# A change to a kernel

A Trainium2 kernel in raw Bass for eight cores. Each change is traced through the code before it is run; then its result is given, and at the end why.

## The inputs

From the reference program:

~~~python
kernel_name = 'mk_macaron_d1_jaxref_1024_28f417'
def setup_inputs(seed: int = 0):
    np.random.seed(seed)
    _w = jnp.asarray
    def _L0_attn_setup():
        import jax, jax.numpy as jnp
        import numpy as np
        D_MODEL = 1024
        NUM_HEADS = 16
        HEAD_DIM = D_MODEL // NUM_HEADS
        MAX_SEQ_LEN = 2048
        def _rope_tables(seq_len, head_dim):
            inv_freq = 1.0 / 10000.0 ** (jnp.arange(0, head_dim, 2, dtype=jnp.float32) / head_dim)
            pos = jnp.arange(seq_len, dtype=jnp.float32)
            freqs = jnp.einsum('i,j->ij', pos, inv_freq)
            return (jnp.cos(freqs), jnp.sin(freqs))
        def _apply_rope(x, cos_half, sin_half):
            x_even = x[..., ::2]
            x_odd = x[..., 1::2]
            rot_even = x_even * cos_half - x_odd * sin_half
            rot_odd = x_even * sin_half + x_odd * cos_half
            return jnp.stack([rot_even, rot_odd], axis=-1).reshape(x.shape)
        key = jax.random.key(seed)
        ks = jax.random.split(key, 9)
        B, S = (2, 2048)
        glorot = lambda k: jax.random.normal(k, (D_MODEL, D_MODEL), dtype=jnp.float32) * (1.0 / np.sqrt(D_MODEL))
        return {'x': jax.random.normal(ks[0], (B, S, D_MODEL), dtype=jnp.float32), 'wq': glorot(ks[1]), 'bq': jnp.zeros((D_MODEL,), jnp.float32), 'wk': glorot(ks[2]), 'bk': jnp.zeros((D_MODEL,), jnp.float32), 'wv': glorot(ks[3]), 'bv': jnp.zeros((D_MODEL,), jnp.float32), 'wo': glorot(ks[4]), 'bo': jnp.zeros((D_MODEL,), jnp.float32)}
    _L0_attn_in = _L0_attn_setup()
    def _L0_ffn_setup():
        import jax, jax.numpy as jnp
        import numpy as np
        NUM_EXPERTS = 8
        EXPERT_CAPACITY = 2.0
        DIM = 1024
        HIDDEN_DIM = 4096
        key = jax.random.key(seed)
        k_x, k_g, k_w1, k_w2 = jax.random.split(key, 4)
        n, t, d, f, e = (8, 1024, DIM, HIDDEN_DIM, NUM_EXPERTS)
        x = jax.random.normal(k_x, (n, t, d), dtype=jnp.float32)
        gate_w = jax.random.normal(k_g, (e, d), dtype=jnp.float32) * 0.02
        w1 = jax.random.normal(k_w1, (e, d, f), dtype=jnp.float32) * 0.02
        w2 = jax.random.normal(k_w2, (e, f, d), dtype=jnp.float32) * 0.02
        return {'x': x, 'gate_w': gate_w, 'w1': w1, 'w2': w2}
    _L0_ffn_in = _L0_ffn_setup()
    _d = {
        "L0_attn_x": _L0_attn_in["x"],
        "L0_attn_wq": _L0_attn_in["wq"],
        "L0_attn_bq": _L0_attn_in["bq"],
        "L0_attn_wk": _L0_attn_in["wk"],
        "L0_attn_bk": _L0_attn_in["bk"],
        "L0_attn_wv": _L0_attn_in["wv"],
        "L0_attn_bv": _L0_attn_in["bv"],
        "L0_attn_wo": _L0_attn_in["wo"],
        "L0_attn_bo": _L0_attn_in["bo"],
        "L0_ffn_gate_w": _L0_ffn_in["gate_w"],
        "L0_ffn_w1": _L0_ffn_in["w1"],
        "L0_ffn_w2": _L0_ffn_in["w2"],
    }
    _x0 = _d["L0_attn_x"]
    _d["L0_attn_x"] = jax.random.normal(jax.random.fold_in(jax.random.key(seed), 1), (8, 4096, 1024), dtype=_x0.dtype)
    del _x0
    return _d
~~~

## The kernel

This version passes the check below. Parts that the changes do not touch are left out, as marked.

~~~python
import numpy as np
from contextlib import ExitStack
from itertools import chain, count
import concourse.bass as bass
import concourse.mybir as mybir
from concourse.bass import IndirectOffsetOnAxis
from concourse.bass_utils import run_bass_kernel_spmd
F32 = mybir.dt.float32
BF16 = mybir.dt.bfloat16
U32 = mybir.dt.uint32
I32 = mybir.dt.int32
ALU = mybir.AluOpType
AF = mybir.ActivationFunctionType
AX = mybir.AxisListType.X
S_LEN, D, H, DH, E, FF = 4096, 1024, 16, 64, 8, 4096
NT = S_LEN // 128
NCORES = 8
CAP = 1024
SEARCH = 15
def host_consts():
    c = {}
    c["ident"] = np.eye(128, dtype=np.float32)
    c["identf"] = np.eye(128, dtype=np.float32)
    k2 = np.arange(128)
    same = k2[:, None] % 8 == k2[None, :] % 8
    c["blk"] = same.astype(np.float32)
    c["tri"] = (same & (k2[:, None] < k2[None, :])).astype(np.float32)
    c["iota128"] = np.broadcast_to(np.arange(128, dtype=np.float32), (128, 128)).copy()
    c["iota8"] = np.broadcast_to(np.arange(8, dtype=np.float32), (128, 8)).copy()
    masks = np.zeros((128, 4 * SEARCH), np.uint32)
    for it in range(SEARCH):
        for j in range(4):
            masks[:, 4 * it + j] = j << (28 - 2 * it)
    c["masks"] = masks
    tokval = np.zeros((128, NT, E, 2), np.float32)
    tokval[..., 0] = np.arange(NT)[None, :, None]
    tokval[..., 1] = np.arange(128)[:, None, None]
# ... lines 38 to 43 stand in the diff
    c["cos_t"] = np.cos(freqs).astype(np.float32)
    c["sin_t"] = np.sin(freqs).astype(np.float32)
    return c
CONST_SPECS = {
    "ident": ([128, 128], F32, BF16), "identf": ([128, 128], F32, F32),
    "blk": ([128, 128], F32, BF16), "tri": ([128, 128], F32, BF16),
# ... lines 50 to 55 stand in the diff
    "_ldx0": 128, "_ldx1": 128, "_ldx2": 128, "_ldx3": 128, "_xst0": 176, "_xst1": 176, "_xst2": 160,
    "_var": 32, "_sd": 32, "_xn": 32, "_trD": 32, "_trE": 32, "_gts": 32,
    "_sx": 1, "_ex": 1, "_pr": 1, "_prT": 1, "_cn": 15, "_ct": 15, "_rt": 1, "_of": 1, "_ps": 1, "_pT": 1,
    "_lA": 16, "_lM": 16, "_ls": 8, "_vals": 1, "_ga0": 128, "_ga1": 128, "_ga2": 128, "_ga3": 128, "_ga4": 128, "_ga5": 128, "_ga6": 128, "_ga7": 128,
    "_xiD": 8, "_xiE": 8, "_xt": 896,
    "_hp": 256, "_gel": 256, "_yp": 128, "_yev": 128,
    "_sca0": 512, "_sca1": 512, "_sca2": 512, "_sca3": 512,
    "_w1l0": 352, "_w1l1": 352, "_w1l2": 336, "_w1l3": 336, "_w1l4": 336, "_w1l5": 336,
    "_w2A": 1024, "_w2B": 1024,
}
ATTN_SEMS = (
    "_wq", "_wk", "_wv", "_wo", "_bl", "_xl0", "_xl1", "_xl2", "_cs0", "_cs1", "_xn", "_axD",
    "_axE0", "_axE1", "_axE2", "_axE3", "_axE4", "_axE5", "_rt", "_vone", "_rp", "_vr", "_xt0", "_xt1", "_qt0", "_qt1", "_kt0", "_kt1", "_ks0", "_ks1", "_vs0", "_vs1", "_kl0", "_kl1", "_vl0", "_vl1",
    "_qk", "_ex", "_pv", "_mk", "_oE", "_rS0", "_rS1", "_rc", "_rd0", "_rd1", "_bc", "_nm",
    "_xr0", "_xr1", "_x2v", "_xs0", "_xs1", "_n2", "_ns0", "_ns1", "_nt0", "_nt1", "_gs", "_st", "_sd", "_rb",
)
NP = 4
def pair_steps(c):
    return 4 * (c + 1)
def first_step(gp):
    c, p = gp // 8, gp % 8
    return 16 * c * (c + 1) + p * pair_steps(c)
def stream(c):
    ca, co = c + 1, c - 1
    if c == 7:
        yield from (("apply", 22, 0), ("stats", 23, 0), ("pause", 0, 0), ("root", 23, 0), ("gate", 22, 0),
                    ("apply", 23, 0), ("pause", 0, 0), ("pause", 0, 0), ("gate", 23, 0))
    if c < 7:
        for j in range(4):
            t = {0: 4 * co - 2, 3: 4 * co}.get(j, -1)
            for part in range(6):
# ... lines 87 to 162 left out
def build_program():
# ... lines 164 to 176 left out
    cdram["tokval"] = nc.dram_tensor("c_tokval", [128, NT * E * 2], F32, kind="ExternalInput").ap()
# ... lines 178 to 181 left out
    kT_d = nc.dram_tensor("kT_d", [8, 128, S_LEN], BF16, kind="Internal").ap()
    v_d = nc.dram_tensor("v_d", [8, 128, NT, 130], BF16, kind="Internal").ap()
# ... lines 184 to 186 left out
    def semaphores(stage, names):
        return {n: es.enter_context(nc.semaphore(stage + n)) for n in names}
    G = semaphores("", ("c_ld", "c_ldg", "wbf"))
    csb = {}
    for k, (sh, dt, sbdt) in CONST_SPECS.items():
        csb[k] = es.enter_context(nc.sbuf_tensor("s_" + k, sh, sbdt))
    csb["gateT"] = es.enter_context(nc.sbuf_tensor("s_gateT", [128, 64], BF16))
    def _(sync):
        for k, (sh, dt, sbdt) in CONST_SPECS.items():
            if sbdt == dt:
                sync.dma_start(out=csb[k][:], in_=cdram[k]).then_inc(G["c_ld"], 16)
    block.sync(_)
    def _(gp):
        for k, (sh, dt, sbdt) in CONST_SPECS.items():
            if sbdt != dt:
                gp.dma_start(out=csb[k][:], in_=cdram[k]).then_inc(G["c_ldg"], 16)
        gp.dma_start(out=csb["gateT"][:].rearrange("p (c e) -> p c e", c=8),
# ... lines 204 to 209 left out
    def emit_ffn(t, run, S, src, target, copy_in, fence, scored):
        ffn = ExitStack()
        sb = lambda name, sh, dt: ffn.enter_context(nc.sbuf_tensor(t + name, sh, dt))
        ps = lambda name, sh, dt: ffn.enter_context(nc.psum_tensor(t + name, sh, dt))
        at = {name: run * per_run for name, per_run in FFN_COUNTS.items()}
        def wait_stage(eng):
            for sem, value in fence:
                eng.wait_ge(sem, value)
# ... lines 218 to 233 left out
        vals4 = vals[:].rearrange("p (i e v) -> p i e v", i=NT, e=E)
# ... lines 235 to 237 left out
        xnb = [sbe(f"_xn{i}", [128, D], BF16) for i in range(3)]
# ... lines 239 to 243 left out
        mx = sbe("_mx", [128, NT], F32)
        sm = sbe("_sm", [128, NT], F32)
# ... lines 246 to 280 left out
        def _(sync):
            wait_stage(sync)
            for i in range(0 if scored else NT):
                if i >= 4:
                    sync.wait_ge(S["_xn"], at["_xn"] + i - 3)
# ... lines 286 to 289 left out
            for k in range(NT if scored else NT - 4, NT):
                sync.wait_ge(S["_xn"], at["_xn"] + k + 1)
# ... lines 292 to 304 left out
        def _(s):
            wait_stage(s)
            s.wait_ge(G["c_ld"], C_LD)
            for i in range(0 if scored else NT + 1):
                if i < NT:
                    s.wait_ge(S["_var"], at["_var"] + i + 1)
                    s.activation(out=sd[i % 2][:], in_=mv[i % 2][:, 1:2], func=AF.Sqrt, bias=csb["eps"][:]).then_inc(S["_sd"], 1)
                if i >= 1:
# ... lines 313 to 316 left out
                    s.copy(out=xnT[k % 2][:], in_=ln_tr[k % 2]).then_inc(S["_trE"], 1)
            s.activation(out=sd[0][:], in_=csb["eps"][:], func=AF.Exp)
            s.wait_ge(S["_sx"], at["_sx"] + 1)
            s.activation(out=prob[:], in_=prob[:], func=AF.Exp).then_inc(S["_ex"], 1)
        block.scalar(_)
        def _(v):
# ... lines 323 to 326 left out
            for i in range(0 if scored else NT + 1):
                if i < NT:
# ... lines 329 to 336 left out
                if i >= 1:
# ... lines 338 to 346 left out
                    v.drain().then_inc(S["_xn"], 1)
            if not scored:
                v.wait_ge(S["_gts"], at["_gts"] + NT)
            sc3 = (scores[:] if scored else score).rearrange("p (i e) -> p i e", e=E)
# ... lines 351 to 353 left out
            v.tensor_tensor(out=pr3, in0=sc3, in1=mx[:].unsqueeze(2).to_broadcast([128, NT, E]), op=ALU.subtract)
            v.drain().then_inc(S["_sx"], 1)
            v.wait_ge(S["_ex"], at["_ex"] + 1)
# ... lines 357 to 360 left out
            v.tensor_tensor(out=pr3, in0=pr3, in1=mx[:].unsqueeze(2).to_broadcast([128, NT, E]), op=ALU.mult)
# ... lines 362 to 364 left out
            v.tensor_copy(cand[:], csb["masks"][:, 0:4])
            for it in range(SEARCH):
# ... lines 367 to 371 left out
                step = csb["masks"][:, 4 * (it + 1):4 * (it + 2)] if it + 1 < SEARCH else csb["masks"][:, 0:1].to_broadcast([128, 4])
# ... lines 373 to 433 left out
        def _(tn):
# ... lines 435 to 437 left out
            for i in range(0 if scored else NT + 1):
                if i < NT:
                    tn.wait_ge(S["_xn"], at["_xn"] + i + 1)
                    if i >= 2:
                        tn.wait_ge(S["_trE"], at["_trE"] + i - 1)
                    for dc in range(8):
                        inst = tn.transpose(ln_tr[i % 2][:, dc * 128:(dc + 1) * 128], xnb[i % 3][:, dc * 128:(dc + 1) * 128], csb["ident"][:])
                    inst.then_inc(S["_trD"], 1)
                if i >= 1:
                    k = i - 1
                    tn.wait_ge(S["_trE"], at["_trE"] + k + 1)
                    for dc in range(8):
                        inst = tn.matmul(score[:, k * 8:(k + 1) * 8], xnT[k % 2][:, dc * 128:(dc + 1) * 128],
                                         csb["gateT"][:, dc * 8:(dc + 1) * 8], start=(dc == 0), stop=(dc == 7))
                    inst.then_inc(S["_gts"], 1)
            tn.wait_ge(S["_pr"], at["_pr"] + 1)
            for hi in range(2):
                inst = tn.transpose(tr_ps.ap()[:, hi * 128:(hi + 1) * 128], prob[:, hi * 128:(hi + 1) * 128], csb["identf"][:])
            inst.then_inc(S["_prT"], 1)
            for it in range(SEARCH):
                tn.wait_ge(S["_cn"], at["_cn"] + it + 1)
                tn.matmul(count, csb["blk"][:], cnt[:], start=True, stop=True).then_inc(S["_ct"], 1)
            tn.wait_ge(S["_rt"], at["_rt"] + 1)
            tn.matmul(offset[:, 0:4], csb["tri"][:], tot[:], start=True, stop=True)
            tn.matmul(offset[:, 4:8], csb["blk"][:], tot[:], start=True, stop=True).then_inc(S["_of"], 1)
            tn.wait_ge(S["_ps"], at["_ps"] + 1)
            for hi in range(2):
                inst = tn.transpose(tr_ps.ap()[:, hi * 128:(hi + 1) * 128], sgt[:, hi * 128:(hi + 1) * 128], csb["identf"][:])
            inst.then_inc(S["_pT"], 1)
        block.tensor(_)
        def _(gp):
            def load_w1(n):
                gp.dma_start(out=w1sb[n % 6][:], in_=w1[n]).then_inc(S[f"_w1l{n % 6}"], 16)
            def load_w2(half, e, k):
                gp.dma_start(out=w2sb[half][:, k * 2048:(k + 1) * 2048], in_=w2[16 * e + 8 * half + k]).then_inc(S["_w2A" if half == 0 else "_w2B"], 16)
            def gather(e):
                gp.wait_ge(S["_ls"], at["_ls"] + e + 1)
                if e == 1:
                    gp.wait_ge(S["_xiD"], at["_xiD"] + 8)
                elif e >= 2:
                    gp.wait_ge(S["_xt"], at["_xt"] + 128 * (e - 1))
                for j in range(8):
                    gp.indirect_dma_start(out=xin_st[:, j * D:(j + 1) * D], out_offset=None, in_=xn_sp,
                                          in_offset=IndirectOffsetOnAxis(ap=idx[e % 2][:, j:j + 1], axis=0)).then_inc(S[f"_ga{j}"], 16)
            def scatter(e, half, j):
                n = 16 * e + 8 * half + j
                gp.wait_ge(S["_yev"], at["_yev"] + n + 1)
                if half == 0 and j == 0:
                    if e >= 1:
                        for s4 in range(4):
                            gp.wait_ge(S[f"_sca{s4}"], at[f"_sca{s4}"] + 64 * e)
                    elif copy_in:
                        gp.wait_ge(S["_ini"], at["_ini"] + 128)
# ... lines 491 to 500 stand in the diff
            g1 = gp1[:].rearrange("p (i e) -> p i e", e=E)
            g2 = gp2[:].rearrange("p (i e) -> p i e", e=E)
            gp.tensor_scalar(out=gp1[:], in0=prob[:], scalar1=0.5, scalar2=None, op0=ALU.mult)
            gp.drain()
            gp.tensor_copy(vals4[:, :, :, 2], g1)
            gp.drain()
            gp.tensor_tensor(out=g2, in0=g1, in1=vals4[:, :, :, 2], op=ALU.subtract)
            gp.drain()
            gp.tensor_copy(vals4[:, :, :, 3], g2)
            gp.drain()
            gp.tensor_tensor(out=g1, in0=g2, in1=vals4[:, :, :, 3], op=ALU.subtract)
# ... lines 512 to 517 stand in the diff
            for e in range(E):
                for m in range(10):
                    gp.wait_ge(S["_hp"], at["_hp"] + 32 * e + 2 * m + 2)
                    load_w1(16 * e + m + 6)
                    if e == 0:
                        load_w2(m // 8, 0, m % 8)
                    elif m % 2 == 1:
                        load_w2(1, e, m // 2)
                    if copy_in and 1 <= e <= 4 and m % 2 == 0 and m < 8:
                        gp.dma_start(out=wbf[e - 1][:, m * 1024:(m + 2) * 1024],
                                     in_=wqkvo[("wq", "wk", "wv", "wo")[e - 1]][:, m * 1024:(m + 2) * 1024]).then_inc(G["wbf"], 16)
                    if m == 9 and e + 1 < E:
                        gather(e + 1)
                if e >= 1:
                    load_w2(1, e, 5)
                for half in range(2):
                    for j in range(8):
                        scatter(e, half, j)
                        if half == 0 and e == 0 and j < 6:
                            load_w2(1, 0, 2 + j)
                        elif half == 0 and e >= 1 and j < 2:
                            load_w2(1, e, 6 + j)
                        if half == 0 and j >= 2 and e + 1 < E:
                            load_w1(16 * (e + 1) + j - 2)
                        elif half == 1 and e + 1 < E:
                            load_w2(0, e + 1, j)
        block.gpsimd(_)
        def _(tn):
            def list_half(e, hf):
                tn.wait_ge(S["_lA"], at["_lA"] + 2 * e + hf + 1)
                hot = hotA0 if (e, hf) == (0, 1) else hotA
                for i16 in range(16):
                    i = 16 * hf + i16
                    inst = tn.matmul(listed, hot[:, i16 * 128:(i16 + 1) * 128], hotB[:, i * 40:(i + 1) * 40], start=(i == 0), stop=(i == NT - 1))
                inst.then_inc(S["_lM"], 1)
            def turn(j):
                for dc in range(8):
                    inst = tn.transpose(xi_tr[j % 2][:, dc * 128:(dc + 1) * 128], xin_st[:, j * D + dc * 128:j * D + (dc + 1) * 128], csb["ident"][:])
# ... lines 556 to 594 left out
        def _(s):
            def untangle(j):
                s.wait_ge(S["_xiD"], at["_xiD"] + j + 1)
                s.copy(out=xinT[:].rearrange("p (c t) -> p c t", c=8)[:, :, j * 128:(j + 1) * 128],
# ... lines 599 to 606 left out
        def _(v):
            def make_list(e):
# ... lines 609 to 611 left out
                v.tensor_tensor(out=hot8[:].rearrange("p (i j) -> p i j", j=8), in0=je.to_broadcast([128, NT, 8]),
                                in1=csb["iota8"][:].unsqueeze(1).to_broadcast([128, NT, 8]), op=ALU.is_equal)
# ... lines 614 to 616 left out
                v.tensor_tensor(out=hotB[:].rearrange("p (i v j) -> p i v j", v=5, j=8),
                                in0=hot8[:].rearrange("p (i j) -> p i j", j=8).unsqueeze(2).to_broadcast([128, NT, 5, 8]),
                                in1=vals4[:, :, e, :].unsqueeze(3).to_broadcast([128, NT, 5, 8]), op=ALU.mult)
                for hf in range(2):
# ... lines 621 to 623 left out
                    v.tensor_tensor(out=hot[:].rearrange("p (i q) -> p i q", q=128),
                                    in0=pe[:, 16 * hf:16 * hf + 16, :].to_broadcast([128, 16, 128]),
                                    in1=csb["iota128"][:].unsqueeze(1).to_broadcast([128, 16, 128]), op=ALU.is_equal)
# ... lines 627 to 657 left out
    def emit_attn(t, fence, weights_free):
        att = ExitStack()
        sb = lambda name, sh, dt: att.enter_context(nc.sbuf_tensor(t + name, sh, dt))
        ps = lambda name, sh, dt: att.enter_context(nc.psum_tensor(t + name, sh, dt))
        S = semaphores(t, ATTN_SEMS)
        def wait_stage(eng):
            for sem, value in fence:
                eng.wait_ge(sem, value)
        w_sb = {m: sb("_" + m, [128, 8 * D], BF16) for m in ("wq", "wk", "wv", "wo")}
        brow = sb("_brow", [4, D], BF16)
        kbuf = [sb(f"_kb{i}", [128, S_LEN], BF16) for i in range(2)]
        vbuf = [sb(f"_vb{i}", [128, NT * 130], BF16) for i in range(2)]
        QT = [sb(f"_QT{i}", [128, 8 * 512], BF16) for i in range(2)]
        OT = [sb(f"_OT{i}", [128, 8 * 512], BF16) for i in range(2)]
        kst = [sb(f"_kst{i}", [128, D], BF16) for i in range(2)]
        vst = [sb(f"_vst{i}", [128, 8 * 130], BF16) for i in range(2)]
        xb = [sb(f"_xb{i}", [128, D], F32) for i in range(3)]
        xnb = [sb(f"_xn{i}", [128, D], BF16) for i in range(2)]
        xnT = [sb(f"_xnT{i}", [128, D], BF16) for i in range(2)]
        cosb = [sb(f"_cos{i}", [128, 2 * 32], F32) for i in range(2)]
        sinb = [sb(f"_sin{i}", [128, 2 * 32], F32) for i in range(2)]
        nsin = sb("_nsin", [128, 32], F32)
        x2t = [sb(f"_x2t{i}", [128, D], F32) for i in range(2)]
        t1 = [sb("_t1", [128, 512], F32)[:], x2t[0][:, 0:512]]
        t2 = [sb("_t2", [128, 512], F32)[:], x2t[0][:, 512:1024]]
        qkb = [[sb(f"_rot{m}{i}", [128, D], BF16) for i in range(2)] for m in "qk"]
        P = [sb(f"_P{i}", [128, 1024], BF16) for i in range(NP)]
        oU = [sb(f"_oU{i}", [65, 512], F32) for i in range(4)]
        bc = sb("_bcr", [64, 1024], F32)
        R = [sb(f"_R{i}", [128, 8], F32) for i in range(2)]
        Rr = [sb(f"_Rr{i}", [128, 8], F32) for i in range(2)]
        xn2 = sb("_xn2", [128, D], BF16)
        xnT2 = sb("_xnT2", [128, D], BF16)
        bst = sb("_bst", [128, 12], F32)
        mv = sb("_mv", [128, 2], F32)
# ... lines 693 to 698 stand in the diff
        x2_turned = [(f"_nt{i % 2}", 16 * (i // 2 + 1)) for i in range(30)] + [("_xt0", 272), ("_xt1", 272)]
        xn2s = [xn2] * 28 + [xnb[0], xnb[1], qkb[0][0], qkb[0][1]]
        xnT2s = [xnT2] * 28 + [xnT[0], xnT[1], kst[0], kst[1]]
        s_ps = [ps(f"_s{i}", [128, 1024], F32) for i in range(2)]
        o_ps = [ps(f"_o{i}", [128, 512], F32) for i in range(2)]
        ax_ps = [ps(f"_ax{i}", [128, 512], F32) for i in range(2)]
        banks = [ax_ps[0].ap(), ax_ps[1].ap()] + [s_ps[i // 2].ap()[:, i % 2 * 512:i % 2 * 512 + 512] for i in range(4)]
        def axf(u):
# ... lines 707 to 722 stand in the diff
            sync.wait_ge(G["wbf"], 256)
            for r, m in enumerate(("wq", "wk", "wv", "wo")):
                sync.dma_start(out=w_sb[m][:], in_=wbf[r]).then_inc(S["_" + m], 16)
            wait_stage(sync)
            def load_x(i):
                if i < NT:
                    if i >= 3:
                        sync.wait_ge(S["_xn"], i - 2)
                    sync.dma_start(out=xb[i % 3][:], in_=x_res[i * 128:(i + 1) * 128, :]).then_inc(S[f"_xl{i % 3}"], 16)
            def load_angles(k):
                if k < 16:
                    if k >= 2:
                        sync.wait_ge(S["_rp"], 8 * (k - 1))
                    for tab, name in ((cosb, "cos_t"), (sinb, "sin_t")):
                        sync.dma_start(out=tab[k % 2][:].rearrange("p (i c) -> p i c", i=2),
                                       in_=cdram[name][k * 256:(k + 1) * 256, :].rearrange("(i p) c -> p i c", p=128)).then_inc(S[f"_cs{k % 2}"], 16)
            def store_v(i):
                sync.wait_ge(S["_vr"], 2 * (i + 1))
                sync.dma_start(out=v_d[:, :, i, :].rearrange("c p v -> p c v"),
                               in_=vst[i % 2][:].rearrange("p (c v) -> p c v", c=8)).then_inc(S[f"_vs{i % 2}"], 16)
            def turn_x(i):
                if i < NT:
                    sync.wait_ge(S["_xn"], i + 1)
                    if i >= 2:
                        sync.wait_ge(S["_axD"], units_through(i - 2))
                    sync.dma_start_transpose(out=xnT[i % 2][:].rearrange("p (c s) -> p c s", c=8), in_=xnb[i % 2][:]).then_inc(S[f"_xt{i % 2}"], 16)
            def turn_q(i):
                ca, j = i // 4, i % 4
                sync.wait_ge(S["_rp"], 4 * i + 2)
                if ca >= 2:
                    sync.wait_ge(S["_qk"], first_step(8 * (ca - 1)))
                sync.dma_start_transpose(out=QT[ca % 2][:].rearrange("p (c s) -> p c s", c=8)[:, :, j * 128:(j + 1) * 128],
# ... lines 755 to 767 stand in the diff
                elif i in (28, 29, 30):
                    sync.wait_ge(S["_xn"], NT)
                else:
                    before = i - 2 if i < 28 else 26
                    sync.wait_ge(S["_n2"], before + 1)
                    sync.wait_ge(S[f"_xs{before % 2}"], 16 * (before // 2 + 1))
                sync.dma_start(out=x2s[i][:], in_=x_res[i * 128:(i + 1) * 128, :]).then_inc(S[x1_loaded[i][0]], 16)
            def store_x2(i):
                sync.wait_ge(S["_x2v"], 2 * (i + 1))
                sync.dma_start(out=out[i * 128:(i + 1) * 128, :], in_=x2s[i][:]).then_inc(S[f"_xs{i % 2}"], 16)
            def turn_x2(i):
                sync.wait_ge(S["_n2"], i + 1)
                if i < 28:
                    sync.wait_ge(S["_gs"], i)
                elif i < 30:
                    sync.wait_ge(S["_axD"], units_through(NT - 1))
                else:
                    sync.wait_ge(S[f"_ks{i % 2}"], 256)
                sync.dma_start_transpose(out=xnT2s[i][:].rearrange("p (c s) -> p c s", c=8), in_=xn2s[i][:]).then_inc(S[x2_turned[i][0]], 16)
                sync.dma_start(out=xn_sp[i * 128:(i + 1) * 128, :], in_=xn2s[i][:]).then_inc(S[f"_ns{i % 2}"], 16)
            def fill(c):
                if c == 7:
                    for i in (28, 29, 30):
                        load_x1(i)
                for kind, i, part in stream(c):
                    if kind == "proj":
                        if part == 0:
                            load_x(i + 3)
                            turn_x(i + 1)
                            if i % 4 >= 1:
# ... lines 798 to 828 left out
            def sums_out(gp):
                b = gp % 2
                for h in range(2):
                    sync.wait_ge(S["_oE"], 2 * gp + h + 1)
                    sync.dma_start(out=R[b][:, 4 * h:4 * h + 4], in_=oU[2 * b + h][64:65, :]).then_inc(S[f"_rS{b}"], 16)
# ... lines 834 to 876 left out
        def _(gp_):
# ... lines 878 to 881 left out
            def fill(c):
                for kind, i, part in stream(c):
# ... lines 884 to 886 left out
                    if m < 2:
# ... lines 888 to 891 left out
                        gp_.tensor_tensor(out=qkb[m][i % 2][:, half * 512:(half + 1) * 512], in0=t1[r % 2], in1=t2[r % 2],
                                          op=ALU.add).then_inc(S["_rp"], 1)
                    yield
            def mask(g, k):
                gp_.wait_ge(S["_ex"], g + 1)
# ... lines 897 to 900 left out
                pass
            pieces, done = chain.from_iterable(fill(c) for c in range(8) if sums_on_gpsimd(c)), 0
            for c in range(8):
                for p in range(8):
                    for k in range(pair_steps(c)):
                        g = first_step(8 * c + p) + k
                        if 1 <= k <= 4:
                            mask(g - 1, k - 1)
                        due = fill_due(c, p * pair_steps(c) + k)
                        for done in range(done + 1, due + 1):
                            next(pieces, None)
                        if k == 3 and c == 0:
                            mask(g, 3)
        block.gpsimd(_)
        def _(s):
            wait_stage(s)
            units = count()
            def fill(c):
                for kind, i, part in stream(c):
                    if kind in ("proj", "out"):
                        for _p in range(8):
                            yield
                        u = next(units)
                        if kind == "proj" and part >= 4:
                            s.wait_ge(S["_axD"], u + 1)
                            if i >= 2:
                                s.wait_ge(S[f"_vs{i % 2}"], 16 * (i // 2))
                            s.copy(out=vst[i % 2][:].rearrange("p (h f) -> p h f", f=65)[:, 8 * (part - 4):8 * (part - 4) + 8, 0:64],
                                   in_=axf(u).rearrange("p (h f) -> p h f", f=64)).then_inc(bank_free(u), 1)
                            s.drain().then_inc(S["_vr"], 1)
                        yield
# ... lines 932 to 937 stand in the diff
            pieces, done = chain.from_iterable(fill(c) for c in range(8) if copies_on_scalar(c)), 0
            for c in range(8):
                for p in range(8):
                    gp = 8 * c + p
                    for k in range(pair_steps(c)):
                        g = first_step(gp) + k
                        q0 = 128 * k if k < 4 else 0
                        s.wait_ge(S["_qk"], g + 1)
                        if g >= NP:
# ... lines 947 to 953 stand in the diff
                        for done in range(done + 1, due + 1):
                            next(pieces, None)
            s.wait_ge(S["_rp"], 4 * NT)
            s.activation(out=late[:, 20:21], in_=csb["eps"][:], func=AF.Sqrt)
            for k in range(5):
                if k < 4:
                    s.wait_ge(S["_st"], k + 1)
                    s.activation(out=late[:, 8 + k:9 + k], in_=late[:, 2 * k + 1:2 * k + 2], func=AF.Sqrt, bias=csb["eps"][:]).then_inc(S["_sd"], 1)
                if k >= 1:
                    i = 27 + k
                    s.wait_ge(S["_rb"], k)
                    s.wait_ge(S[f"_{'xq'[i // 30]}t{i % 2}"], 256)
                    s.activation(out=xn2s[i][:], in_=x2s[i][:], func=AF.Identity, scale=late[:, 11 + k:12 + k],
                                 bias=late[:, 15 + k:16 + k]).then_inc(S["_n2"], 1)
            s.activation(out=late[:, 21:22], in_=csb["eps"][:], func=AF.Exp)
        block.scalar(_)
        def _(tn):
            wait_stage(tn)
            units = count()
            def project(i, m, half):
                u = next(units)
                if UNIT_TURN[u] > 0:
                    tn.wait_ge(bank_free(u), UNIT_TURN[u])
                if i == 0 and half == 0:
                    tn.wait_ge(S["_" + m], 16)
                    tn.wait_ge(S["_bl"], 64)
                for dc in range(8):
                    tn.matmul(axf(u), xnT[i % 2][:, dc * 128:(dc + 1) * 128],
                              w_sb[m][:, dc * D + half * 512:dc * D + half * 512 + 512], start=(dc == 0), stop=False)
                    yield
                r = ("wq", "wk", "wv").index(m)
                tn.matmul(axf(u), csb["sel4"][:, r * 128:(r + 1) * 128], brow[:, half * 512:(half + 1) * 512],
                          start=False, stop=True).then_inc(S["_axD"], 1)
                yield
            def out_project(co, j, half):
# ... lines 989 to 992 left out
                for p in range(8):
                    tn.wait_ge(S["_nm"], 8 * co + p + 1)
                    tn.matmul(axf(u), OT[co % 2][:, p * 512 + j * 128:p * 512 + (j + 1) * 128],
                              w_sb["wo"][:, p * D + half * 512:p * D + half * 512 + 512], start=(p == 0), stop=False)
                    yield
                tn.matmul(axf(u), csb["sel4"][:, 3 * 128:4 * 128], brow[:, half * 512:(half + 1) * 512],
                          start=False, stop=True).then_inc(S["_axD"], 1)
                yield
            def gate(i):
                u = next(units)
                tn.wait_ge(bank_free(u), UNIT_TURN[u])
                tn.wait_ge(S[x2_turned[i][0]], x2_turned[i][1])
                for dc in range(8):
                    inst = tn.matmul(axf(u)[:, 0:8], xnT2s[i][:, dc * 128:(dc + 1) * 128], csb["gateT"][:, dc * 8:(dc + 1) * 8],
                                     start=(dc == 0), stop=(dc == 7))
                inst.then_inc(S["_axD"], 1)
                yield
            def fill(c):
                for kind, i, part in stream(c):
                    if kind == "proj":
                        if part == 0:
                            tn.wait_ge(S[f"_xt{i % 2}"], 16 * (i // 2 + 1))
                        yield from project(i, ("wq", "wk", "wv")[part // 2], part % 2)
                    elif kind == "out":
                        yield from out_project(i // 4, i % 4, part)
                    elif kind == "gate":
                        yield from gate(i)
                    elif kind == "pause":
                        yield
            def score(gp, k):
                c, p = gp // 8, gp % 8
# ... lines 1024 to 1031 stand in the diff
                if g >= 2:
                    tn.wait_ge(S["_ex"], g - 1)
                else:
                    for b in (2 * g + 2, 2 * g + 3):
# ... lines 1036 to 1042 stand in the diff
                c = gp // 8
                g = first_step(gp) + k
                kb = 4 * c + k if k < 4 else k - 4
                q0 = 128 * k if k < 4 else 0
                if k == 0:
                    tn.wait_ge(S[f"_vl{gp % 2}"], 16 * (gp // 2 + 1))
                if k < 4:
                    tn.wait_ge(S["_mk"], 4 * gp + k + 1)
                else:
                    tn.wait_ge(S["_ex"], g + 1)
                for h in range(2):
                    if k == 0 and gp >= 1:
                        tn.wait_ge(S["_oE"], 2 * gp - 1 + h)
                    inst = tn.matmul(o_ps[h].ap()[0:65, q0:512], vbuf[gp % 2][:, kb * 130 + 65 * h:kb * 130 + 65 * h + 65],
                                     P[g % NP][:, h * 512 + q0:(h + 1) * 512], start=(k == 0), stop=(k == pair_steps(c) - 1))
                inst.then_inc(S["_pv"], 1)
            for _x in fill(-1):
                pass
            pieces, done = chain.from_iterable(fill(c) for c in range(8)), 0
            for done in range(1, AHEAD_FIRST + 1):
                next(pieces)
            for c in range(8):
                for p in range(8):
                    gp = 8 * c + p
                    for k in range(pair_steps(c)):
                        score(gp, k)
                        if k > 3:
                            weigh(gp, k - 2)
                        elif k == 3:
                            weigh(gp, 0)
                        elif k < 2 and gp >= 1:
# ... lines 1074 to 1086 left out
        def _(v):
            wait_stage(v)
            units = count()
            def ln_stats(i):
                if i < NT:
# ... lines 1092 to 1111 left out
            def ln_root(i):
                if i < NT:
                    root(mv, nw)
            def ln_apply(i):
                if i < NT:
                    if i >= 2:
                        v.wait_ge(S[f"_xt{i % 2}"], 16 * (i // 2))
                    v.tensor_scalar(out=xnb[i % 2][:], in0=xb[i % 3][:], scalar1=mv[:, 0:1], scalar2=nw[:, 2:3],
                                    op0=ALU.subtract, op1=ALU.mult).then_inc(S["_xn"], 1)
            def rotate(c, u, i, m, half):
# ... lines 1122 to 1144 left out
                if not sums_on_gpsimd(c):
                    if half == 0:
                        v.wait_ge(S[f"_{'qk'[m]}t{i % 2}"], 16 * (i // 2))
                    v.tensor_tensor(out=qkb[m][i % 2][:, half * 512:(half + 1) * 512], in0=t1[n], in1=t2[n],
# ... lines 1149 to 1222 left out
                        yield
                    elif kind == "pause":
                        yield
            def take(gp):
                v.wait_ge(S["_pv"], first_step(gp) + pair_steps(gp // 8))
                for h in range(2):
                    v.tensor_copy(oU[2 * (gp % 2) + h][:], o_ps[h].ap()[0:65, :]).then_inc(S["_oE"], 1)
            def invert(gp):
                v.wait_ge(S[f"_rS{gp % 2}"], 32 * (gp // 2 + 1))
                v.reciprocal(out=Rr[gp % 2][:], in_=R[gp % 2][:]).then_inc(S["_rc"], 1)
            def share(gp):
                c, p = gp // 8, gp % 8
                v.wait_ge(S["_bc"], 16 * (gp + 1))
                v.drain()
                for h in range(2):
                    inst = v.tensor_tensor(out=OT[c % 2][64 * h:64 * h + 64, p * 512:(p + 1) * 512], in0=oU[2 * (gp % 2) + h][0:64, :],
                                           in1=bc[:, h * 512:(h + 1) * 512], op=ALU.mult)
                inst.then_inc(S["_nm"], 1)
            for i in range(2):
                v.memset(vst[i][:], 1.0)
            v.drain().then_inc(S["_vone"], 1)
            for i in range(2):
                ln_stats(i)
                ln_root(i)
                ln_apply(i)
                v.drain()
            for _x in fill(-1):
                pass
            pieces, done = chain.from_iterable(fill(c) for c in range(8)), 0
            for c in range(8):
# ... lines 1253 to 1259 stand in the diff
                            next(pieces, None)
                        if k == pair_steps(c) - 1:
                            if gp >= 2:
                                share(gp - 2)
                                v.drain()
                            if gp >= 1:
                                invert(gp - 1)
            for _x in pieces:
                pass
            take(63)
            share(62)
            root(mv2, nw2)
            invert(63)
            ln2_apply(27)
            share(63)
            for _x in fill(8):
                pass
        block.vector(_)
        att.close()
        return [(S["_xs0"], 256), (S["_xs1"], 256), (S["_ns0"], 256), (S["_ns1"], 256), (S["_gs"], NT)]
    ffn_sems = semaphores("f", FFN_COUNTS)
    done1 = emit_ffn("a", 0, ffn_sems, x_in, x_res, True, [], False)
    done2 = emit_attn("c", done1, (ffn_sems["_yp"], 16 * E - 8))
    done3 = emit_ffn("b", 1, ffn_sems, out, out, False, done2, True)
    def _(sync):
        for sem, value in done3:
            sync.wait_ge(sem, value)
    block.sync(_)
    es.close()
    return nc
def make_in_maps(L0_attn_x, L0_attn_wq, L0_attn_bq, L0_attn_wk, L0_attn_bk,
# ... lines 1291 to 1293 left out
    perm = np.concatenate([h * DH + np.r_[np.arange(0, DH, 2), np.arange(1, DH, 2)]
                           for h in range(H)])
    def by_row(w):
        return np.ascontiguousarray(w.reshape(8, 128, D).transpose(1, 0, 2)).reshape(128, 8 * D)
    shared = {
        "wq": by_row(L0_attn_wq[:, perm]), "wk": by_row(L0_attn_wk[:, perm]),
        "wv": by_row(L0_attn_wv), "wo": by_row(L0_attn_wo),
        "bq": np.ascontiguousarray(L0_attn_bq[perm]).reshape(1, D),
        "bk": np.ascontiguousarray(L0_attn_bk[perm]).reshape(1, D),
        "bv": np.ascontiguousarray(L0_attn_bv).reshape(1, D),
        "bo": np.ascontiguousarray(L0_attn_bo).reshape(1, D),
        "gate_wT": np.ascontiguousarray(L0_ffn_gate_w.T),
        "w1": np.ascontiguousarray(L0_ffn_w1.reshape(E, 8, 128, 16, 2, 128).transpose(0, 3, 2, 4, 1, 5)).reshape(E * 16, 128, 2048),
        "w2": np.ascontiguousarray(L0_ffn_w2.reshape(E, 8, 4, 128, 2, 512).transpose(0, 4, 1, 3, 2, 5)).reshape(E * 16, 128, 2048),
# ... lines 1308 to 1311 left out
    for b in range(L0_attn_x.shape[0]):
        m = dict(shared)
        m["x"] = np.ascontiguousarray(L0_attn_x[b])
        in_maps.append(m)
    return in_maps
def kernel(**inputs):
# ... lines 1318 to 1320 left out
    return np.stack([res.results[b]["out"] for b in range(NCORES)], axis=0)
~~~

## The check

Each version is built for the chip and then run in the instruction-level simulator with its race detector on. The run must end, and the outputs must be finite and agree with the reference within bounds. A version can fail by a data race, a semaphore race, a deadlock, NaN or inf, wrong values, a read of memory that it has not written, or a refusal by the build. The simulator fills memory that was never written with NaN and refuses most reads of bytes that still belong to an earlier tile.

## Change 1, to the kernel above

~~~diff
--- before.py
+++ after.py
@@ -38,6 +38,7 @@
     c["tokval"] = tokval.reshape(128, NT * E * 2)
     c["sel4"] = np.repeat(np.eye(4, dtype=np.float32), 128, axis=1)
     c["eps"] = np.full((128, 1), 1e-5, np.float32)
+    c["minus20"] = np.full((128, 1), -20.0, np.float32)
     inv_freq = (1.0 / 10000.0 ** (np.arange(0, DH, 2, dtype=np.float32) / DH)).astype(np.float32)
     pos = np.arange(S_LEN, dtype=np.float32)
     freqs = (pos[:, None] * inv_freq[None, :]).astype(np.float32)
@@ -50,6 +51,7 @@
     "iota128": ([128, 128], F32, BF16), "iota8": ([128, 8], F32, BF16),
     "masks": ([128, 4 * SEARCH], U32, U32),
     "sel4": ([4, 512], F32, BF16), "eps": ([128, 1], F32, F32),
+    "minus20": ([128, 1], F32, F32),
 }
 FFN_COUNTS = {
     "_ini": 128, "_tv": 16,
@@ -491,10 +493,6 @@
                 gp.indirect_dma_start(out=target.rearrange("s (h c) -> (s h) c", h=2),
                                       out_offset=IndirectOffsetOnAxis(ap=idx2[e % 2][:, 2 * j + half:2 * j + half + 1], axis=0),
                                       in_=ysb[n % 4][:], in_offset=None, compute_op=ALU.add).then_inc(S[f"_sca{n % 4}"], 16)
-            if not scored:
-                gp.wait_ge(S["_xn"], at["_xn"] + NT)
-            for n in range(6):
-                load_w1(n)
             gp.wait_ge(S["_tv"], at["_tv"] + 16)
             gp.tensor_copy(vals4[:, :, :, 0:2], tvs[:].rearrange("p (i e v) -> p i e v", i=NT, e=E))
             gp.wait_ge(S["_pr"], at["_pr"] + 1)
@@ -512,6 +510,8 @@
             gp.drain()
             gp.tensor_copy(vals4[:, :, :, 4], g1)
             gp.drain().then_inc(S["_vals"], 1)
+            for n in range(6):
+                load_w1(n)
             for k3 in range(0 if scored else 3):
                 gp.wait_ge(S[f"_xst{k3}"], at[f"_xst{k3}"] + FFN_COUNTS[f"_xst{k3}"])
             gather(0)
@@ -693,6 +693,7 @@
         nw = sb("_nw", [128, 5], F32)
         mv2 = sb("_mv2", [128, 2], F32)
         nw2 = sb("_nw2", [128, 5], F32)
+        k0 = OT[1]
         x2s = [x2t[i % 2] for i in range(28)] + [xb[0], xb[1], xb[2], x2t[0]]
         x1_loaded = [(f"_xr{i % 2}", 16 * (i // 2 + 1)) for i in range(28)] + [("_xl0", 192), ("_xl1", 192), ("_xl2", 176), ("_xr0", 240)]
         late = t1[0]
@@ -707,16 +708,22 @@
             return banks[UNIT_BANK[u]]
         def bank_free(u):
             return S[f"_axE{UNIT_BANK[u]}"]
+        def turned_k(i):
+            if i < 4:
+                return k0[:].rearrange("p (c s) -> p c s", c=8)[:, :, i * 128:(i + 1) * 128]
+            return kst[i % 2][:].rearrange("p (c s) -> p c s", c=8)
         def load_kv(eng, gp):
             c, p, b = gp // 8, gp % 8, gp % 2
             if gp >= 2:
                 eng.wait_ge(S["_pv"], first_step(gp - 1))
-            if p == 0:
+            if p == 0 or c == 0:
                 for par in range(2):
-                    eng.wait_ge(S[f"_ks{par}"], 32 * (c + 1))
+                    if c >= 1:
+                        eng.wait_ge(S[f"_ks{par}"], 32 * (c + 1))
                     eng.wait_ge(S[f"_vs{par}"], 32 * (c + 1))
             keys = 512 * (c + 1)
-            eng.dma_start(out=kbuf[b][:, 0:keys], in_=kT_d[p][:, 0:keys]).then_inc(S[f"_kl{b}"], 16)
+            if c >= 1:
+                eng.dma_start(out=kbuf[b][:, 0:keys], in_=kT_d[p][:, 0:keys]).then_inc(S[f"_kl{b}"], 16)
             eng.dma_start(out=vbuf[b][:, 0:4 * (c + 1) * 130], in_=v_d[p][:, 0:4 * (c + 1), :].rearrange("p t v -> p (t v)")).then_inc(S[f"_vl{b}"], 16)
         def _(sync):
             sync.wait_ge(*weights_free)
@@ -755,13 +762,13 @@
                                          in_=qkb[0][i % 2][:]).then_inc(S[f"_qt{i % 2}"], 16)
             def turn_k(i):
                 sync.wait_ge(S["_rp"], 4 * i + 4)
-                if i >= 2:
+                if i >= 6:
                     sync.wait_ge(S[f"_ks{i % 2}"], 16 * (i // 2))
-                sync.dma_start_transpose(out=kst[i % 2][:].rearrange("p (c s) -> p c s", c=8), in_=qkb[1][i % 2][:]).then_inc(S[f"_kt{i % 2}"], 16)
+                sync.dma_start_transpose(out=turned_k(i), in_=qkb[1][i % 2][:]).then_inc(S[f"_kt{i % 2}"], 16)
             def store_k(i):
                 sync.wait_ge(S[f"_kt{i % 2}"], 16 * (i // 2 + 1))
                 sync.dma_start(out=kT_d[:, :, i * 128:(i + 1) * 128].rearrange("c p s -> p c s"),
-                               in_=kst[i % 2][:].rearrange("p (c s) -> p c s", c=8)).then_inc(S[f"_ks{i % 2}"], 16)
+                               in_=turned_k(i)).then_inc(S[f"_ks{i % 2}"], 16)
             def load_x1(i):
                 if i < 2:
                     sync.wait_ge(S["_rp"], 32)
@@ -932,6 +939,12 @@
                     elif kind == "gate":
                         next(units)
                         yield
+            def take(gp):
+                s.wait_ge(S["_pv"], first_step(gp + 1))
+                if gp >= 2:
+                    s.wait_ge(S["_nm"], gp - 1)
+                for h in range(2):
+                    s.copy(out=oU[2 * (gp % 2) + h][:], in_=o_ps[h].ap()[0:65, :]).then_inc(S["_oE"], 1)
             s.wait_ge(S["_vone"], 1)
             for _x in fill(-1):
                 pass
@@ -947,7 +960,9 @@
                             s.wait_ge(S["_pv"], g - NP + 1)
                         s.activation(out=P[g % NP][:].rearrange("p (h q) -> p h q", h=2)[:, :, q0:512],
                                      in_=s_ps[g % 2].ap().rearrange("p (h q) -> p h q", h=2)[:, :, q0:512],
-                                     func=AF.Exp, scale=0.125).then_inc(S["_ex"], 1)
+                                     func=AF.Exp, scale=0.125, bias=csb["minus20"][:]).then_inc(S["_ex"], 1)
+                        if k == 1 and 1 <= gp <= 48:
+                            take(gp - 1)
                         if k == 2 and p < 7 and c < 7:
                             load_kv(s, gp + 1)
                         due = fill_due(c, p * pair_steps(c) + k)
@@ -1024,8 +1039,13 @@
                 g = first_step(gp) + k
                 kb = 4 * c + k if k < 4 else k - 4
                 q0 = 128 * k if k < 4 else 0
+                keys = kbuf[gp % 2][:, kb * 128:(kb + 1) * 128] if c >= 1 else k0[:, p * 512 + kb * 128:p * 512 + (kb + 1) * 128]
+                if gp == 0 and k == 0:
+                    for par in range(2):
+                        tn.wait_ge(S[f"_kt{par}"], 32)
                 if k == 0:
-                    tn.wait_ge(S[f"_kl{gp % 2}"], 16 * (gp // 2 + 1))
+                    if c >= 1:
+                        tn.wait_ge(S[f"_kl{gp % 2}"], 16 * (gp // 2 - 3))
                     if p == 0:
                         for par in range(2):
                             tn.wait_ge(S[f"_qt{par}"], 32 * (c + 1))
@@ -1036,7 +1056,7 @@
                         tn.wait_ge(S[f"_axE{b}"], 4)
                 for h in range(2):
                     inst = tn.matmul(s_ps[g % 2].ap()[:, h * 512 + q0:(h + 1) * 512],
-                                     kbuf[gp % 2][64 * h:64 * h + 64, kb * 128:(kb + 1) * 128],
+                                     keys[64 * h:64 * h + 64, :],
                                      QT[c % 2][64 * h:64 * h + 64, p * 512 + q0:(p + 1) * 512], start=True, stop=True)
                 inst.then_inc(S["_qk"], 1)
             def weigh(gp, k):
@@ -1253,7 +1273,7 @@
                 for p in range(8):
                     gp = 8 * c + p
                     for k in range(pair_steps(c)):
-                        if k == 1 and gp >= 1:
+                        if k == 1 and gp >= 49:
                             take(gp - 1)
                         due = fill_due(c, p * pair_steps(c) + k)
                         for done in range(done + 1, due + 1):
~~~

### Trace

1. Hunks in order.
- `host_consts` and `CONST_SPECS`: a new F32 [128,1] constant `minus20`.
- FFN gpsimd: the wait `_xn >= at + NT` and the six `load_w1(n)` go. The six loads return after the `_vals` increment, touching `w1sb[0..5]` and `_w1l0..5`.
- `k0 = OT[1]`, a [128, 4096] BF16 alias. `turned_k(i)` selects `k0` for i<4 and `kst[i%2]` otherwise.
- `load_kv`: chunk 0 loads no keys and waits `_vs` for every pair.
- `turn_k` waits `_ks` only from i=6. `store_k` reads `turned_k(i)`.
- ScalarE gains `take` for pairs 0..47 (`oU`, `o_ps`, `_oE`, `_pv`, `_nm`). The exp gains a bias.
- `score` reads `k0` for c=0, waits `_kt` once, and uses a new `_kl` count.
- VectorE's `take` starts at gp 49.

2. Is `minus20` written before it is read? Its two dtypes are both F32, so the sync loop `if sbdt == dt` loads it and increments `c_ld`. ScalarE did `s.wait_ge(G["c_ld"], C_LD)` in the first FFN, before any attention exp on that queue. The line defining `C_LD` and the creation of `cdram` entries are left out; `eps` travels the same path. A [128,1] F32 bias is a legal ACTIVATE operand. It adds 4 bytes per partition before padding.

3. Does exp(s/8 - 20) harm the values? The factor e^-20 = 2e-9 multiplies both the numerator and the ones-column sum in row 64, so it cancels after `reciprocal`. A first row with one key at s/8 = -6 gives about 5e-12, well inside BF16 and FP32 range. Masking comes after exp (`mask` waits `_ex`). The values hold.

4. The moved W1 loads. The old loads preceded gpsimd's reads of `tvs` and `prob` and its writes of `gp1`, `gp2`, `vals`, so a later issue adds no new overlap with those. Is the removed `_xn` wait replaced? gpsimd now passes `_pr` first. For an unscored run `_pr` follows VectorE's `_gts >= NT`, and each `_gts` follows `_xn` on TensorE. That is stronger. The first consumer is the expert loop, after the lists, which need `_vals`; nothing before `_vals` is shown to need W1. The slot order 0..5, then m+6, is unchanged.

5. Layout of `k0`. `turned_k(i)` writes [:, c, i*128:(i+1)*128] of "p (c s)" with s=512, the same shape as `turn_q`'s target. The read is `p*512 + kb*128` with kb=k in 0..3, so pair 3, k=2 reads columns 1792:1920, which i=2 writes at c=3. `keys[64*h:64*h+64]` starts at partition 0 or 64, like the QT operand.

6. `_kt` on TensorE. At gp 0, k 0 it waits `_kt0 >= 32` and `_kt1 >= 32`, covering i=0,2 and i=1,3. Could turn 4 supply part of the 32? The unmodified `turn_k(4)` waited `_ks0 >= 32` on the sync queue, so `store_k(2)` must stand before it in that program. `store_k(2)` waits `_kt0 >= 32`, so turn 4 is issued only once both have landed. Likewise turn 2 follows `store_k(0)`'s wait for 16. The counts are unambiguous.

7. `_ks` now has several stores in flight. Stores 0, 2 and 4 may overlap on `_ks0`. The first wait is `turn_k(6)` at 16*3 = 48, exactly all three, with store 6 not yet issued. The chunk 1 wait is 64 = stores 0,2,4,6, and `turn_k(8)` also waits 64 before store 8 can follow. No wait at 16 or 32 remains in the printed code. On `kst`: turns 4 and 5 find both slots unused, turn 6 reuses slot 0 after store 4, and turn 7 waits `_ks1 >= 48` for store 5. The Trainium skill's DMA page warns about two DMAs sharing one semaphore when a partial total can be filled by the later one; here every threshold is the full total issued.

8. When does `OT[1]` become an attention output? First in `share(8)`, called at the end of pair 10. It must follow TensorE's reads of `k0` (pairs 0..7) and stores 0..3. `share(8)` waits `_bc`, preceded by `invert(8)` on `_rS`, which follows `sums_out(8)` on `_oE`, which follows ScalarE's `take(8)` on `_pv >= first_step(9)`. That lies after scores 0..8 on TensorE. Score 8 waited `_kl0 >= 16`, whose load was issued after `_ks` 64 on both parities. Both readers are ordered.

9. `load_kv` without keys. Chunk 0 pairs 1..7 load from ScalarE, and V rows of `v_d` need stores 0..3. Formerly the `_kl` chain carried that; now each call waits `_vs0` and `_vs1 >= 32`. Could store 4 fake it? The printed ScalarE copy waits `_vs >= 16*(i//2)` = 32 for i=4 before refilling `vst`; a VectorE variant, if any, is left out, but the old chunk-0 wait had the same threshold. Can it block? Pair 0's load already had to meet the same 32. For c>=1, p>=1, ScalarE's load follows its `_qk` wait, whose score needed p=0's `_kl`, issued after both waits.

10. `_kl` counts. gp 8 and 9 give 16*(4-3) = 16; gp 10 gives 32; gp 63 gives 16*28 = 448, and odd pairs 9..63 number 28. Buffer release stays `_pv >= first_step(gp-1)`.

11. ScalarE `take`: data. For gp 47 it waits first_step(48) = 672; pair 47 starts at 648 and has 24 steps, so all weighs are done. `oU` slots repeat every two pairs. `take(2)` waits `_nm >= 1`, which is `share(0)`; `take(47)` waits 46, which is `share(45)`. VectorE ran `invert(gp-2)`, after `_rS`, before that share, so the row-64 DMA is done too. TensorE reuses `o_ps[h]` after `_oE >= 2*gp-1+h`. VectorE sees ScalarE's `oU` through `_oE`, sync, `_rS`. A ScalarE read of PSUM into an F32 SBUF tile is legal.

12. Handover of `_oE`. ScalarE does takes 0..47 (96 increments); VectorE does 48..62 in the loop and 63 at the end. `take(48)` waits for pair 48's weighs, the first of which waited `_oE >= 96`. The two incrementing engines are ordered.

13. Does the new wait deadlock? At gp, k=1, ScalarE has issued exp(gp,0) and exp(gp,1). TensorE's last weigh of gp-1 comes at k=1 and needs only exps of gp-1 and masks, which need those exps. The `_nm` condition needs VectorE at the end of pair gp-1, with pieces already due. ScalarE has finished its pieces through k=0. TensorE blocks on `_oE` only at k=3, in `weigh(gp,0)`. Formerly VectorE took at the same point, before the same pieces, and its program order already placed `share(gp-3)` before `take(gp-1)`. A bank freed by a ScalarE piece at k=1 would matter only if TensorE ran pieces between score and weigh at k=1; the printed order is score then weigh, and the piece loop is left out. VectorE's bank frees lived under that same constraint. No cycle appears.

14. Weighing up: no fault follows from the printed lines. Remaining risk sits in unseen lines (`C_LD`, sync's schedule, the piece loop). The riskiest new access is VectorE's overwrite of `OT[1]` while `k0` may still be read or stored; it is closed by `load_kv`'s `eng.wait_ge(S[f"_ks{par}"], 32 * (c + 1))`, followed by the `_kl` and `_pv` chain. The forecast is a pass.

Verdict before the run: it passes the check (chance of passing: 86 in 100).

### Result

The version passed the check. It also gave the right result on a Trainium2 chip.

## Why change 1 passed

A near version failed with a data race:

~~~text
RaceCondition: Single-core race (core 0)
READ(v_d) without proper synchronization with prior op WRITE(v_d) that updates c_vs1 to 32, but this READ only waited on c_vs1 >= 16. Both are SDMA packets (numbered per (queue, engine) ring, over the whole run, in the order their producers registered them): prior is packets on HWDGE queue of SP (qSPDynamicHW) engines 0,1,2,3,4,5,6,7,8,9,10,11,12,13,14,15 (#168 on engine 0); current is packets on HWDGE queue of Activation (qActDynamicHW) engines 0,1,2,3,4,5,6,7,8,9,10,11,12,13,14,15 (#0 on engine 0): different DMA queues, and nothing but a waited semaphore orders packets across queues. Remedy: [cut]
[cut]
~~~

From that version to this one:

~~~diff
--- before.py
+++ after.py
@@ -717,7 +717,8 @@
             if gp >= 2:
                 eng.wait_ge(S["_pv"], first_step(gp - 1))
-            if p == 0:
+            if p == 0 or c == 0:
                 for par in range(2):
-                    eng.wait_ge(S[f"_ks{par}"], 32 * (c + 1))
+                    if c >= 1:
+                        eng.wait_ge(S[f"_ks{par}"], 32 * (c + 1))
                     eng.wait_ge(S[f"_vs{par}"], 32 * (c + 1))
             keys = 512 * (c + 1)
~~~

The place most easily broken is chunk 0's V load. The key load for chunk 0 is gone, so `score(0, 0)` no longer waits on `_kl0`, only on `_kt`, `_qt` and the bank counts `_axE2` and `_axE3`, none of which counts a V store. Before the change, that `_kl0` wait stood behind pair 0's load, whose `p == 0` branch had waited `_vs` >= 32 on both parities. ScalarE reaches `load_kv(s, gp + 1)` through its `_qk` wait, so it inherited the order.

Without that chain, ScalarE's own program holds only the `vst` reuse wait, `16 * (i // 2)`, which is 16 for i = 3. The near version kept `if p == 0:`, and its message says so exactly: a READ of `v_d` on the Activation queue against SP's WRITE that takes `c_vs1` to 32, while the reader "only waited on c_vs1 >= 16".

The passing version tests `if p == 0 or c == 0:`, so each chunk 0 load first waits `_vs0` and `_vs1` >= 32, all four stores. The `if c >= 1:` inside drops only `_ks`, whose data chunk 0 takes from `k0`. The deciding rule, that only a waited semaphore orders packets on different queues, is in the message; the Trainium skill's DMA page also says that nothing but the completion semaphore orders dependent DMAs.

The trace in hindsight. The forecast was right. Step 9 decided it: it saw that "Formerly the `_kl` chain carried that" and that each chunk 0 call now waits both `_vs` at 32. The near run confirms that reading. 

Step 14 ranked the reuse of `OT[1]` as riskiest; the near failure points to the V load instead, which step 9 had already closed. Steps 2, 4 and 13 rested partly on left-out lines (`C_LD`, the W1 consumers, the piece loop and the weigh order at k = 1), and step 6 inferred the store order from the old wait. The pass settles those doubts for this schedule in the simulator; the chip run gave the right result.

To carry over. When a change removes a DMA load and the wait on its semaphore, list every other load that was ordered only through that wait, and check that each now stands behind a wait, its own or an inherited one, for its own source's full store count.
